# A change to a kernel

A Trainium2 kernel in raw Bass. Each change is traced through the code before it is run; then its result is given, and at the end why.

## The inputs

From the reference program:

~~~python
kernel_name = 'mk_gnn_ffn_d2_gnn_r16_5e4a3f'
~~~

The reference program's inputs, by name, type and shape:

~~~text
x: float32 [3125, 256]
src: int32 [53125]
dst: int32 [53125]
L0_gnn_Wl0: float32 [256, 512]
L0_gnn_bl0: float32 [512]
L0_gnn_Wr0: float32 [256, 512]
L0_gnn_gamma0: float32 [512]
L0_gnn_beta0: float32 [512]
L0_gnn_Wl1: float32 [512, 512]
L0_gnn_bl1: float32 [512]
L0_gnn_Wr1: float32 [512, 512]
L0_gnn_gamma1: float32 [512]
L0_gnn_beta1: float32 [512]
L0_gnn_Wl2: float32 [512, 256]
L0_gnn_bl2: float32 [256]
L0_gnn_Wr2: float32 [512, 256]
L0_gnn_gamma2: float32 [256]
L0_gnn_beta2: float32 [256]
L0_ffn_W_fx: float32 [256, 512]
L0_ffn_b_fx: float32 [512]
L0_ffn_W_x: float32 [256, 512]
L0_ffn_b_x: float32 [512]
L0_ffn_W_slice: float32 [64, 64]
L0_ffn_b_slice: float32 [64]
L0_ffn_W_q: float32 [64, 64]
L0_ffn_W_k: float32 [64, 64]
L0_ffn_W_v: float32 [64, 64]
L0_ffn_W_out: float32 [512, 256]
L0_ffn_b_out: float32 [256]
L0_ffn_temperature: float32 [1, 8, 1, 1]
L1_gnn_W1: float32 [256, 256]
L1_gnn_b1: float32 [256]
L1_gnn_W2: float32 [256, 256]
L1_gnn_b2: float32 [256]
L1_gnn_a: float32 [1]
L1_ffn_Wr: float32 [256, 8]
L1_ffn_br: float32 [8]
L1_ffn_ln_g: float32 [8, 256]
L1_ffn_ln_b: float32 [8, 256]
L1_ffn_W1: float32 [8, 256, 1024]
L1_ffn_b1: float32 [8, 1024]
L1_ffn_W2: float32 [8, 1024, 256]
L1_ffn_b2: float32 [8, 256]
~~~

## The kernel

This version passes the check below. Parts that the changes do not touch are left out, as marked.

~~~python
import concourse.bass as bass
from concourse import mybir
from contextlib import ExitStack, contextmanager
P = 128
N = 3125
EDGES = 53125
F = 256
HID = 512
T = -(-N // P)
TAIL = N - (T - 1) * P
BT = 5
NB = T // BT
BC = BT * P
HB = BC // 2
# ... lines 15 to 21 left out
EPS = 1e-5
# ... lines 23 to 25 left out
EXPERTS, EH = 8, 1024
# ... lines 27 to 33 left out
ALU, ACT, AX = mybir.AluOpType, mybir.ActivationFunctionType, mybir.AxisListType
class Order:
    def __init__(self, eng, sem):
        self.eng, self.sem, self.base, self.n, self.turn, self.per = eng, sem, 0, 0, None, 0
    def mark(self, ins):
        ins.then_inc(self.sem, 1)
        self.n += 1
    def settle(self):
        if self.turn is None:
            self.eng.wait_ge(self.sem, self.base + self.n)
        else:
            self.eng.wait_ge(self.sem, self.turn * self.per + (self.base + self.n))
    @contextmanager
    def loop(self, count, per):
        self.base, self.n = self.base + self.n, 0
        with self.eng.Fori(0, count) as i:
            self.turn, self.per = i, per
            yield i
            assert self.n == per, (self.n, per)
        self.base, self.n, self.turn = self.base + count * per, 0, None
    @contextmanager
    def loop_from(self, first, end, per):
        self.base, self.n = self.base + self.n - first * per, 0
        with self.eng.Fori(first, end) as i:
            self.turn, self.per = i, per
            yield i
            assert self.n == per, (self.n, per)
        self.base, self.n, self.turn = self.base + end * per, 0, None
def build(nc, x, src, dst, w, out):
    ctx = ExitStack()
    with ctx:
# ... lines 65 to 70 left out
        def runs(ap, **k):
            return ap.rearrange("p (a b) -> p a b", **k)
# ... lines 73 to 81 left out
        harena = sb("harena", [P, 12864])
        tarena = sb("tarena", [P, 4 * T * P])
        xrows = sb("xrows", [P, T, F])
        wl = sb("wl", [P, 2048])
        wr = sb("wr", [P, 2048])
        feat = sb("feat", [P, 4, BC])
        late = sb("late", [P, T * P])
        wxs = sb("wxs", [P, 2, HID])
        ident = sb("ident", [P, P])
        ident16 = sb("ident16", [P, P], fp16)
        ones = sb("ones", [P, P])
        ones16 = sb("ones16", [P, P], fp16)
        tri = sb("tri", [P, P])
        ln_st = sb("ln_st", [P, T, 6])
        ln_mv = sb("ln_mv", [P, T, 2])
        ln_r = sb("ln_r", [P, T])
        ln_s = sb("ln_s", [P, T])
# ... lines 99 to 103 left out
        amax = sb("amax", [P, T])
        sc = sb("sc", [P, 4])
        sc1 = sb("sc1", [1, 4])
        slice_bias = sb("slice_bias", [1, HID])
        chunk = [ring[:, :].bitcast(fp16)[:, q * BT * BC:(q + 1) * BT * BC].rearrange("p (s c) -> p s c", s=BT)
# ... lines 109 to 116 left out
        ps = ctx.enter_context(nc.psum_tensor("ps", [P, 8, 512], fp32))
# ... lines 118 to 146 left out
        urow = feat[:, 2:4, :].rearrange("p a b -> p (a b)").rearrange("p (t c) -> p t c", c=F)
# ... lines 148 to 159 left out
        hrec = harena[:, 11824:11824 + 3 * HEADS].rearrange("p (s h) -> p s h", s=3)
        bout = harena[:, 9472:9472 + F]
        bias_rep = harena[:, 11848:11848 + HID]
        weight_sum = late[:, 2600:2600 + HID]
        zero_row = harena[0:1, 9728:9728 + HID]
        wout = wl[0:DH, :].rearrange("p (h o) -> p h o", h=HEADS)
        wfx = wr[:, 0:1024].rearrange("p (d c) -> p d c", d=2)
        wconv = [wr[:, 1024 + k * 512:1536 + k * 512].rearrange("p (d c) -> p d c", d=2) for k in range(2)]
        bconv = [late[:, k * F:(k + 1) * F] for k in range(2)]
# ... lines 169 to 175 stand in the diff
            conv_halves.append((runs(h16[:, c0:c0 + T * (F + 2)], a=T), runs(h16[:, c0 + T * (F + 2):c0 + T * (2 * F + 2)], a=T)))
        wsquare = late[:, 530:532]
        wnorm = late[:, 532:534]
        wroute = late[:, 600:600 + 2 * EXPERTS].rearrange("p (d e) -> p d e", d=2)
        broute = late[0:1, 616:616 + EXPERTS]
        evec_in = late[0:96, 640:640 + P]
        evec = late[:, 768:768 + 96]
        xn = runs(tarena[:, T * F:2 * T * F], a=T)
        got = [runs(tarena[:, k * T * F:(k + 1) * T * F], a=T) for k in range(2)]
        w1e = [ring[:, s * 4096:s * 4096 + 2048].rearrange("p (d h) -> p d h", d=2) for s in range(2)]
        w2e = [ring[:, s * 4096 + 2048:(s + 1) * 4096].rearrange("p (k o) -> p k o", k=EK) for s in range(2)]
        hT = [harena[:, s * 2048:(s + 1) * 2048].rearrange("p (k n) -> p k n", k=EK) for s in range(2)]
        xin = [runs(harena[:, 4096 + s * CT * F:4096 + (s + 1) * CT * F], a=CT) for s in range(2)]
        xeT = [runs(harena[:, 5120 + s * 2 * CAP:5120 + (s + 1) * 2 * CAP], a=2) for s in range(2)]
        yrow = [runs(harena[:, 6144 + s * CT * F:6144 + (s + 1) * CT * F], a=CT) for s in range(2)]
# ... lines 191 to 198 stand in the diff
        trash_i = harena[:, 9920:9921].bitcast(i32)
        rank, total, ends, starts = (harena[:, 9928 + k * EXPERTS:9928 + (k + 1) * EXPERTS] for k in range(4))
        chunks_i = harena[:, 9960:9960 + EXPERTS].bitcast(i32)
        chunk_no_i = harena[0:1, 9968:9968 + CHUNKS].bitcast(i32)
        chunk_no, chunk_of = harena[0:1, 10000:10000 + CHUNKS], harena[0:1, 10032:10032 + CHUNKS]
        passed = harena[0:1, 10064:10064 + CHUNKS * EXPERTS].rearrange("p (c e) -> p c e", c=CHUNKS)
        consts_ready, filled, edges_in, x_in, zero_ready, zeroed, vec_in = map(sem, (
            "consts_ready", "filled", "edges_in", "x_in", "zero_ready", "zeroed", "vec_in"))
        fold_in, fold_pe, fold_dve = map(sem, ("fold_in", "fold_pe", "fold_dve"))
# ... lines 208 to 210 left out
        chunk_in = [sem(f"chunk_in{q}") for q in range(NB)]
        chunk_used = [sem(f"chunk_used{q}") for q in range(NB)]
        wr_in, wl_in, wr1_in, wl1_in, w2_in = map(sem, ("wr_in", "wl_in", "wr1_in", "wl1_in", "w2_in"))
        dve_order, pool_order = sem("dve_order"), sem("pool_order")
        ln_var, ln_std, bn_done = map(sem, ("ln_var", "ln_std", "bn_done"))
# ... lines 216 to 222 left out
        deg, degdone = fresh("agg0", "deg", "degdone")
# ... lines 224 to 228 left out
        c_ones, c_square, c_norm, c_sum, c_deg, c_hi, c_read, c_h, c_x = fresh(
            "conv", "ones", "squares", "norms", "squares_summed", "degrees", "hi", "sums_read", "hidden", "x")
        r_rows, r_tps, r_tcp, r_lg, r_lgc = fresh("route", "rows", "transposed", "copied", "logits", "logits_copied")
        r_dve, r_pe, r_act, r_trash = fresh("route", "dve", "pe", "act", "trash")
        e_vec_out, tok_zeroed, e_xn, tok_sorted = fresh("expert", "vectors_stored", "rows_zeroed", "rows", "rows_sorted")
# ... lines 234 to 267 left out
        def before(i):
            return 2 if i >= 1 else 1
        DIMS = [(2, 4), (4, 4), (4, 2)]
        PASSES = [1, 2, 1]
        FIRST = [0, NB, 3 * NB, 4 * NB]
        @block.sync
        def _(sp):
# ... lines 275 to 280 left out
            sp.dma_start(xrows[:, 0:T - 1, :], x[0:(T - 1) * P, :].rearrange("(t p) d -> p t d", p=P)).then_inc(x_in, 16)
            sp.dma_start(xrows[0:TAIL, T - 1, :], x[(T - 1) * P:N, :]).then_inc(x_in, 16)
# ... lines 283 to 295 left out
            with sp.Fori(0, NG // LOOK - 1) as i:
                for s in range(LOOK):
                    sp.wait_ge(compared, LOOK * i + (s + 1))
                    sp.dma_start(krow[:, s, :], key_rows[bass.ds(i * (LOOK * GE) + (s + LOOK) * GE, GE)].partition_broadcast(P)).then_inc(krow_in[s], 16)
            sp.wait_ge(scattered, NG * GQ * 16)
            def load_chunks(table, b, done):
                for q in range(NB):
                    sp.wait_ge(chunk_used[q], done)
                    sp.dma_start(chunk_flat[q], table[:, bass.ds(b, 1), q * BT * BC:(q + 1) * BT * BC].rearrange("p o e -> p (o e)")).then_inc(chunk_in[q], 16)
# ... lines 305 to 313 left out
            for q in range(NB):
                sp.wait_ge(chunk_used[q], FIRST[3] + 4 * NB + 1)
            sp.wait_ge(r_act, 2)
            for k0, k1, c0 in ((0, EK, 0), (EK, EK + 2, 64), (EK + 2, EV, 80)):
                sp.dma_start(evec_rows[:, :, k0:k1].rearrange("e p k -> p e k"),
                             evec[:, c0:c0 + EXPERTS * (k1 - k0)].rearrange("p (e k) -> p e k", e=EXPERTS), allow_slow_non_contiguous=True).then_inc(e_vec_out, 16)
            sp.wait_ge(e_vec_out, 16 * 3)
            sp.wait_ge(r_dve, 3)
            def load_rows(c, s):
# ... lines 323 to 327 left out
                sp.dma_start(xin[s], tok_in[bass.ds(c * CAP, CAP), :].rearrange("(i p) d -> p i d", p=P)).then_inc(e_in[s], 16)
# ... lines 329 to 332 left out
            def store_chunk(c, s):
                sp.dma_start(tok_out[bass.ds(c * CAP, CAP), :].rearrange("(i p) d -> p i d", p=P), yrow[s]).then_inc(y_out[s], 16)
# ... lines 335 to 358 left out
        def _(pool):
# ... lines 360 to 425 left out
            rows, tps = conv[0:2]
# ... lines 427 to 449 left out
        def _(act):
            def wait(s, value):
                act.wait_ge(s, value)
                if not isinstance(value, int):
                    act.nop(nofuse=True)
# ... lines 455 to 471 left out
            def ln_sqrt(k):
                wait(ln_var, k)
                nc.scalar.activation(ln_s[:, :], ln_r[:, :], ACT.Sqrt).then_inc(ln_std, 1)
            def bn_sqrt(k, n):
                wait(ln_var, k)
                nc.scalar.activation(bn_k[:, 1, 0:n], bn_k[:, 0, 0:n], ACT.Sqrt).then_inc(ln_std, 1)
            def products_done(l, b, fo, nfo):
                _, _, _, _, _, rps, rdone = ent[l]
                wait(rps, b * nfo + (fo + 2))
# ... lines 481 to 484 left out
            wait(vec_in, 16 * 9)
            wait(zeroed, 16 * (NB + 1))
            wait(tok_zeroed, 16 * 3)
            wait(fold_dve, 5)
            rows, hi, lo, tps, tcopied, rps, rdone = ent[0]
            hh, _ = halves(F)
            with act.Fori(0, NB) as b:
                for i in range(BT):
                    wait(rows, b * BT + (i + 1))
                    nc.scalar.activation(hh[:, bass.ds(b * BT + i, 1), :], urow[:, i:i + 1, :], ACT.Copy, scale=LN_SCALE).then_inc(hi, 1)
                wait(tps, b + 2)
                wait(rps, b * 4 + 1)
                nc.scalar.activation(feat[:, 0:2, :], ps[:, 0:4, :].rearrange("p (f k) c -> p f (k c)", f=2)[:, :, 0:BC], ACT.Copy).then_inc(tcopied, 1)
                for fo in range(4):
                    products_done(0, b, fo, 4)
            with act.Fori(0, NB) as b:
                for q in range(NB):
                    store, s = astore[q % 2], q % 2
                    wait(ad_out[s], b * (16 * (3 - s)) + 16 * (q // 2 + 1))
                    for i in range(BT):
                        n = q * BT + i
                        wait(ad_ps, b * (NB * BT) + (n + 1))
                        nc.scalar.activation(store[:, i, :], ps16[:, 6 + n % 2, 0:BC], ACT.Copy).then_inc(ad_sb, 1)
                    wait(ad_sb, b * (NB * BT) + ((q + 1) * BT + 1))
                    act.dma_start(ad[:, q, bass.ds(b * (BT * BC), BT * BC)], store.rearrange("p i c -> p (i c)")).then_inc(ad_out[s], 16)
            bn_sqrt(2, 4)
            for l in (1, 2):
                rows, hi, lo, tps, tcopied, rps, rdone = ent[l]
                nfo = DIMS[l][1]
                hh, _ = halves(HID)
                wait(bn_done, l)
                if l == 1:
                    wait(sc_ready, 1)
                with act.Fori(0, NB) as b:
                    wait(tps, b * BT + 1)
                    wait(rps, b * nfo + 1)
                    for f in range(4):
                        nc.scalar.activation(feat[:, f, :], tfeat[:, f, nodes(b)], ACT.Relu,
                                             bias=bn_k[:, 3, f:f + 1], scale=bn_k[:, 0, f:f + 1]).then_inc(rows, 1)
                    for i in range(BT):
                        wait(tps, b * BT + (i + 2))
                        t = bass.ds(b * BT + i, 1)
                        if l == 1:
                            nc.scalar.activation(hh[:, t, :], ps[:, i % 4:i % 4 + 1, :], ACT.Copy, scale=sc[:, 0:1]).then_inc(hi, 1)
# ... lines 529 to 532 left out
                if l == 2:
                    hh, _ = halves(F)
                    wait(sc_ready, 2)
                    with act.Fori(0, T) as t:
                        nc.scalar.activation(hh[:, bass.ds(t, 1), :], stage_rows[:, bass.ds(t, 1), :], ACT.Copy, scale=sc[:, 0:1]).then_inc(tcopied, 1)
                bn_sqrt(2 + l, nfo)
            rows, lo, tps = ent[3]
            wait(bn_done, 3)
            with act.Fori(0, NB) as b:
                wait(tps, b * BT + 1)
                for f in range(2):
                    nc.scalar.activation(feat[:, f, :], tfeat[:, f, nodes(b)], ACT.Relu,
                                         bias=bn_k[:, 3, f:f + 1], scale=bn_k[:, 0, f:f + 1]).then_inc(rows, 1)
# ... lines 546 to 550 left out
            def transposed_copy(b, i, tps, tcp, bank, columns, base=0):
                wait(tps, b * BT + (base + BT + i + 1))
                nc.scalar.activation(columns, ps[:, bank, 0:F].rearrange("p (f c) -> p f c", f=2), ACT.Copy).then_inc(tcp, 1)
            def f_copy(t, i):
                wait(f_tps, t + 1)
                nc.scalar.activation(feat[:, 0:2, i * P:(i + 1) * P], ps[:, 7, 0:F].rearrange("p (f c) -> p f c", f=2), ACT.Copy).then_inc(f_tcp, 1)
            def f_exps(t, i):
                wait(f_sub, t + 2)
                nc.scalar.activation(logit[:, i % 3, :], logit[:, i % 3, :], ACT.Exp).then_inc(f_exp, 1)
            def f_weights(t, i):
                wait(f_used, t + (BT + 1))
                nc.scalar.activation(tfeat[:, :, bass.ds(t * P, P)], ps[:, 2 + i % 2, :].rearrange("p (k c) -> p k c", k=4), ACT.Copy).then_inc(f_swc, 1)
            three_stages(act.Fori(1, NB), f_copy, f_exps, f_weights)
            wait(f_dve, 6)
            nc.scalar.activation(att, att, ACT.Exp, scale=DH ** -0.5).then_inc(f_act, 1)
            wait(f_swc, T + 2)
            with act.Fori(0, NB) as b:
                for i in range(BT):
                    wait(f_rps, b * BT + (i + 1))
                    nc.scalar.activation(feat[:, :, i * P:(i + 1) * P], tfeat[:, :, bass.ds(b * BC + i * P, P)], ACT.Copy).then_inc(f_slot, 1)
            ln_sqrt(6)
            wait(c_sum, 1)
            nc.scalar.activation(wnorm, ps[:, 7, 200:202], ACT.Sqrt, scale=float(F)).then_inc(c_norm, 1)
            def conv_rows(k):
                _, tps, tcp, xps, hi, _ = conv
                def copy(t, i):
                    wait(tps, t + (k * T + BT + 1))
                    nc.scalar.activation(feat[:, 0:2, i * P:(i + 1) * P], ps[:, i % 2, 0:F].rearrange("p (f c) -> p f c", f=2), ACT.Copy).then_inc(tcp, 1)
                def high(t, i):
                    wait(xps, t + (k * T + 1))
                    nc.scalar.activation(conv_halves[0][0][:, bass.ds(t, 1), 0:F], ps[:, 2 + i % 2, 0:F].unsqueeze(1), ACT.Copy, scale=sc[:, 0:1]).then_inc(hi, 1)
                wait(sc_ready, 3 + k)
                three_stages(act.Fori(1, NB), copy, high, nothing)
            for c in range(4):
                if c == 0:
                    wait(c_ones, 2)
                if c % 2 == 0:
                    conv_rows(c // 2)
                    with act.Fori(0, NB) as b:
                        wait(c_deg, b + (c // 2 * NB + 1))
# ... lines 591 to 601 stand in the diff
            nc.scalar.activation(evec, ps[:, 6, 0:96], ACT.Copy).then_inc(r_act, 1)
            with act.Fori(0, CHUNKS // 2) as g:
                for s in range(2):
                    for k in range(EK):
                        wait(e_hps, g * (2 * EK) + (s * EK + k + 1))
                        nc.scalar.activation(hT[s][:, k, :], ps[:, k % 4, 0:CAP], ACT.Gelu, bias=evc[s][:, k:k + 1]).then_inc(e_gelu, 1)
        @block.vector
        def _(dve):
            o = Order(dve, dve_order)
            V = nc.vector
# ... lines 612 to 617 left out
            def step(ins):
                o.mark(ins)
                o.settle()
# ... lines 621 to 640 left out
            V.reciprocal(rtemp[0:1, :], temp_row).then_inc(fold_dve, 1)
            dve.wait_ge(fold_pe, 1)
            V.tensor_copy(wxT.rearrange("p h d -> p (h d)"), ps[0:DH, 1:5, :].rearrange("p k c -> p (k c)")).then_inc(fold_dve, 1)
            dve.wait_ge(fold_pe, 2)
            V.tensor_copy(rtemp, ps[:, 7, 0:HEADS]).then_inc(fold_dve, 1)
            dve.wait_ge(fold_pe, 3)
            dve.wait_ge(fold_dve, 3)
            o.mark(V.tensor_tensor(bias_raw.rearrange("p (h g) -> p h g", h=HEADS), ps[0:1, 7, :].rearrange("p (h g) -> p h g", h=HEADS),
                                   bsl_row.unsqueeze(1).to_broadcast([1, HEADS, G]), ALU.add))
            for d in range(2):
                V.tensor_tensor(wxs[:, d, :].rearrange("p (h g) -> p h g", h=HEADS), ps[:, 5 + d, :].rearrange("p (h g) -> p h g", h=HEADS),
                                rtemp.unsqueeze(2).to_broadcast([P, HEADS, G]), ALU.mult).then_inc(fold_dve, 1)
# ... lines 653 to 672 stand in the diff
                return V.tensor_scalar(dst_ap, rows[:, bass.ds(t, 1), :].rearrange("p o c -> p (o c)"), ln_mv[:, bass.ds(t, 1), 0], ln_r[:, bass.ds(t, 1)],
                                       ALU.subtract, ALU.mult)
            def half_scale(k, cols):
                V.tensor_reduce(sc[:, 2:3], amax[:, 0:cols], AX.X, ALU.max).then_inc(sc_col, 1)
                dve.wait_ge(sc_row, k)
                step(V.tensor_reduce(sc1[:, 0:1], ps[0:1, 7, 0:P], AX.X, ALU.max))
                step(V.tensor_scalar(sc1[:, 1:2], sc1[:, 0:1], 1e-30, None, ALU.max))
                V.tensor_scalar(sc1[:, 2:3].bitcast(i32), sc1[:, 1:2].bitcast(i32), 0x7F800000, None, ALU.bitwise_and).then_inc(sc_pow, 1)
                dve.wait_ge(sc_all, k)
                step(V.tensor_scalar(sc[:, 1:2], ps[:, 7, P:P + 1], 2.0 ** -13, None, ALU.mult))
                V.reciprocal(sc[:, 0:1], sc[:, 1:2]).then_inc(sc_ready, 1)
# ... lines 684 to 703 left out
            rows, hi, lo, tps, tcopied, rps, rdone = ent[0]
            hh, hl = halves(F)
            with o.loop_from(1, NB + 1, 2 * LOOK) as i:
# ... lines 707 to 709 left out
                for k in range(BT):
                    normalized(urow[:, k, :], i * BT + (k - BT)).then_inc(rows, 1)
                edges_of(i, False)
                for k in range(BT):
                    dve.wait_ge(hi, i * BT + (k + 2 - BT))
                    t = bass.ds(i * BT + (k - BT), 1)
                    V.scalar_tensor_tensor(out=hl[:, t, :], in0=urow[:, k:k + 1, :], scalar=LN_SCALE, in1=hh[:, t, :],
                                           op0=ALU.mult, op1=ALU.subtract).then_inc(lo, 1)
            with o.loop_from(NB + 1, NG // LOOK, 2 * LOOK) as i:
                edges_of(i, False)
            for l in range(3):
                nfi, nfo = DIMS[l]
                np_ = PASSES[l]
                mean, ops, odone = agg[l]
# ... lines 724 to 726 left out
                def aggregated(b, width):
                    if l == 0:
                        dve.wait_ge(deg, b + 1)
# ... lines 730 to 732 left out
                        V.reciprocal(deginv[:, nodes(b)], deginv[:, nodes(b)]).then_inc(degdone, 1)
# ... lines 734 to 736 left out
                    for k in range(np_):
                        dve.wait_ge(chunk_used[NB - 1], b * np_ + (FIRST[l] + k + 2))
                        for j in range(2):
                            V.scalar_tensor_tensor(out=two(feat[:, 2 * k + j, :]), in0=ps[:, 2 * j:2 * j + 2, 0:HB], scalar=inv,
                                                   in1=two(deginv[:, nodes(b)]), op0=ALU.mult, op1=ALU.mult).then_inc(mean, 1)
                    for fo in range(nfo):
                        if l < 2:
                            dve.wait_ge(ops, b * nfo + (fo + 2))
                            k = 4 + 2 * (fo % 2)
                            V.tensor_tensor(two(tfeat[:, fo, nodes(b)]), ps[:, k:k + 2, 0:HB], two(tfeat[:, fo, nodes(b)]), ALU.add).then_inc(odone, 1)
                        else:
                            dve.wait_ge(mean, b * 2 + (fo + 3))
                            V.tensor_tensor(tfeat[:, fo, nodes(b)], feat[:, fo, :], tfeat[:, fo, nodes(b)], ALU.add).then_inc(odone, 1)
# ... lines 750 to 762 left out
                V.tensor_scalar(bn_k[:, 0, 0:nfo], bn_mv[:, 0:nfo, 1], EPS, None, ALU.add).then_inc(ln_var, 1)
                dve.wait_ge(ln_std, 2 + l)
# ... lines 765 to 767 left out
                V.tensor_tensor(bn_k[:, 3, 0:nfo], vec[l][:, 2, 0:nfo], bn_k[:, 1, 0:nfo], ALU.subtract).then_inc(bn_done, 1)
                if l == 0:
# ... lines 770 to 774 left out
                    rows, hi, lo, tps, tcopied, rps, rdone = ent[1]
                    hh, hl = halves(HID)
# ... lines 777 to 779 left out
                    with dve.Fori(0, NB) as b:
                        for i in range(BT):
                            dve.wait_ge(hi, b * BT + (i + 2))
                            t = bass.ds(b * BT + i, 1)
                            V.scalar_tensor_tensor(out=hl[:, t, :], in0=ps[:, i % 4:i % 4 + 1, :], scalar=sc[:, 0:1], in1=hh[:, t, :],
                                                   op0=ALU.mult, op1=ALU.subtract).then_inc(lo, 1)
                elif l == 1:
                    rows, hi, lo, tps, tcopied, rps, rdone = ent[2]
                    with dve.Fori(0, NB) as b:
                        for i in range(BT):
                            dve.wait_ge(hi, b * BT + (i + 2))
                            V.tensor_reduce(amax[:, bass.ds(b * BT + i, 1)], ps[:, i % 4, 0:F], AX.X, ALU.max,
                                            apply_absolute_value=True).then_inc(lo, 1)
                    dve.wait_ge(lo, T + 1)
                    half_scale(2, T)
                    hh, hl = halves(F)
                    dve.wait_ge(sc_ready, 2)
                    with dve.Fori(0, T) as t:
                        dve.wait_ge(tcopied, t + 2)
                        V.scalar_tensor_tensor(out=hl[:, bass.ds(t, 1), :], in0=stage_rows[:, bass.ds(t, 1), :], scalar=sc[:, 0:1],
                                               in1=hh[:, bass.ds(t, 1), :], op0=ALU.mult, op1=ALU.subtract).then_inc(lo, 1)
                else:
                    rows, lo, tps = ent[3]
                    with dve.Fori(0, NB) as b:
                        for i in range(BT):
                            dve.wait_ge(tps, b * BT + (i + 2))
                            t = bass.ds(b * BT + i, 1)
                            V.tensor_tensor(xrows[:, t, :], ps[:, i % 4:i % 4 + 1, 0:F], xrows[:, t, :], ALU.add).then_inc(lo, 1)
# ... lines 808 to 810 left out
            dve.sem_inc(c_read, BT)
            dve.sem_inc(conv[5], 1)
            dve.sem_inc(r_lgc, 1)
            dve.sem_inc(e_y, 2)
            dve.wait_ge(ent[3][1], T + 1)
            dve.wait_ge(chunk_used[NB - 1], FIRST[3] + 1)
            V.memset(zero_row, 0.0).then_inc(f_zero, 1)
            layernorm_stats(5)
            def f_normal(t, i):
                dve.wait_ge(f_used, t + 1)
                normalized(urow[:, i, :], t).then_inc(f_rows, 1)
            def f_shift(t, i):
# ... lines 823 to 826 left out
                V.tensor_tensor(logit[:, s, :].rearrange(H8, h=HEADS), logit[:, s, :].rearrange(H8, h=HEADS),
                                hmax[:, s, :].unsqueeze(2).to_broadcast([P, HEADS, G]), ALU.subtract).then_inc(f_sub, 1)
# ... lines 829 to 846 left out
            V.reciprocal(rnorm, rnorm).then_inc(f_dve, 1)
# ... lines 848 to 857 left out
            V.tensor_tensor(a4, lg4, hmax[0:DH, 0, :].unsqueeze(2).to_broadcast([DH, HEADS, G]), ALU.subtract).then_inc(f_dve, 1)
# ... lines 859 to 871 left out
            with dve.Fori(0, NB) as b:
                for i in range(BT):
                    dve.wait_ge(f_rps, b * BT + (BT + i + 1))
                    t = bass.ds(b * BT + i, 1)
                    V.tensor_tensor(xrows[:, t, :], ps[:, i % 4:i % 4 + 1, 0:F], xrows[:, t, :], ALU.add).then_inc(f_x, 1)
            dve.wait_ge(f_x, T + 1)
            layernorm_stats(6)
            for hh, _ in conv_halves:
                V.memset(hh[:, :, F:F + 2], 1.0).then_inc(c_ones, 1)
# ... lines 881 to 886 left out
            step(V.tensor_copy(amax[:, 0:1], wnorm[:, 0:1]))
            half_scale(3, 1)
            def conv_normal(t, i):
                dve.wait_ge(conv[1], t + 1)
                normalized(urow[:, i, :], t).then_inc(conv[0], 1)
            def conv_low(k):
                hh, hl = conv_halves[0]
                def low(t, i):
                    dve.wait_ge(conv[4], t + (k * T + 1))
# ... lines 896 to 901 stand in the diff
                if c == 2:
                    o.settle()
                    step(V.tensor_scalar(amax[:, :], amax[:, :], wnorm[:, 1:2], None, ALU.mult))
# ... lines 905 to 911 stand in the diff
                    if c % 2 == 0:
                        dve.nop(nofuse=True)
                        V.reciprocal(rdeg, rdeg).then_inc(c_deg, 1)
                        dve.wait_ge(c_deg, b + (c // 2 * NB + 1))
                    else:
                        step(V.reciprocal(rdeg, rdeg))
                    if c % 2 == 0:
                        hh, hl = conv_halves[1]
                        for i in range(BT):
                            dve.wait_ge(c_hi, b * BT + (c // 2 * T + i + 1))
                            t = bass.ds(b * BT + i, 1)
# ... lines 923 to 962 stand in the diff
                return ap.unsqueeze(2).to_broadcast([P, T, EXPERTS])
            for top, sel in ((top1, sel1), (top2, sel2)):
                step(V.tensor_reduce(top, lgt, AX.X, ALU.max))
                step(V.tensor_tensor(pri, lgt, each(top), ALU.is_equal))
                step(V.tensor_tensor(pri, pri, rank.unsqueeze(1).to_broadcast([P, T, EXPERTS]), ALU.mult))
                step(V.tensor_reduce(first, pri, AX.X, ALU.max))
                step(V.tensor_tensor(sel, pri, each(first), ALU.is_equal))
                if sel is sel1:
                    step(V.scalar_tensor_tensor(out=lgt, in0=sel, scalar=-3e38, in1=lgt, op0=ALU.mult, op1=ALU.add))
            V.tensor_tensor(gate2, top2, top1, ALU.subtract).then_inc(r_dve, 1)
# ... lines 973 to 979 left out
            V.tensor_tensor(picked, sel1, sel2, ALU.add).then_inc(r_dve, 1)
# ... lines 981 to 1004 left out
            V.tensor_scalar(ids, chunk_of, float(EXPERTS - 1), None, ALU.min).then_inc(r_dve, 1)
# ... lines 1006 to 1045 left out
        def _(pe):
            M = nc.tensor.matmul
# ... lines 1048 to 1066 left out
            M(ps[:, 7, 0:HEADS], ones[0:1, :], rtemp[0:1, :], start=True, stop=True).then_inc(fold_pe, 1)
# ... lines 1068 to 1084 left out
            rows, hi, lo, tps, tcopied, rps, rdone = ent[0]
            pe.wait_ge(wr_in, 16)
            pe.wait_ge(fold_dve, 5)
            with pe.Fori(0, NB) as b:
                pe.wait_ge(rows, b * BT + BT)
# ... lines 1090 to 1097 left out
            def aggregate(l, b, k, width, at_rows=None):
                n = b * PASSES[l] + (FIRST[l] + k)
                hh, hl = halves(width)
                if l == 0:
                    pe.wait_ge(agg[0][2], b * 4 + 1)
                for q in range(NB):
                    pe.wait_ge(chunk_in[q], n * 16 + 16)
                    order = [(s, f) for s in range(BT) for f in range(2)]
                    for s, f in (sorted(order, key=lambda sf: sf[1]) if q == 0 else order):
                        t = q * BT + s
                        if l == 0 and f == 0:
                            pe.wait_ge(ad_sb, b * (NB * BT) + (t if t >= 2 else 1))
                            for j in range(BT):
                                ins = nc.tensor.transpose(ps16[:, 6 + t % 2, j * P:(j + 1) * P], chunk[q][:, j, s * P:(s + 1) * P], ident16[:, :])
# ... lines 1112 to 1121 stand in the diff
                            for h in range(2):
                                ins = M(ps[:, 2 * f + h, 0:HB], part[:, t, (2 * k + f) * P:(2 * k + f + 1) * P], chunk[q][:, s, h * HB:(h + 1) * HB],
                                        start=(t == 0 and part is hh), stop=(t == T - 1 and part is hl))
                    ins.then_inc(chunk_used[q], 1)
            def mean_products(l, b, nfi, nfo):
                mean, ops, odone = agg[l]
                pe.wait_ge(mean, (b + 1) * (2 * PASSES[l]) + 2)
                if l == 0:
                    pe.wait_ge(degdone, b + 2)
                    pe.wait_ge(ad_sb, (b + 1) * (NB * BT) + 1)
# ... lines 1132 to 1139 left out
            def half_scale(k):
                pe.wait_ge(sc_col, k)
                M(ps[0:1, 7, 0:P], sc[:, 2:3], ident[:, :], start=True, stop=True).then_inc(sc_row, 1)
                pe.wait_ge(sc_pow, k)
                M(ps[:, 7, P:P + 1], ones[0:1, :], sc1[:, 2:3], start=True, stop=True).then_inc(sc_all, 1)
# ... lines 1145 to 1153 left out
            rows, hi, lo, tps, tcopied, rps, rdone = ent[1]
            pe.wait_ge(wr1_in, 16)
            pe.wait_ge(sc_ready, 1)
            with pe.Fori(0, NB) as b:
                pe.wait_ge(rows, b * 4 + 4)
# ... lines 1159 to 1171 left out
            rows, hi, lo, tps, tcopied, rps, rdone = ent[2]
            pe.wait_ge(w2_in, 32)
            pe.wait_ge(agg[1][2], NB * 4 + 1)
            with pe.Fori(0, NB) as b:
                pe.wait_ge(rows, b * 4 + 4)
# ... lines 1177 to 1187 left out
            rows, lo, tps = ent[3]
            pe.wait_ge(agg[2][0], NB * 2 + 2)
            with pe.Fori(0, NB) as b:
                pe.wait_ge(rows, b * 2 + 2)
# ... lines 1192 to 1199 left out
            pe.sem_inc(r_tps, BT)
# ... lines 1201 to 1205 left out
            M(ps[:, 0, :], ones[0:1, :], slice_bias[:, :], start=True, stop=True).then_inc(f_lg, 1)
# ... lines 1207 to 1212 left out
            def f_logits(t, i):
                pe.wait_ge(f_tcp, t + 2)
                pe.wait_ge(f_sub, t + (2 - before(i)))
# ... lines 1216 to 1218 left out
            def f_tokens(t, i):
                pe.wait_ge(f_sw, t + 1)
                pe.wait_ge(f_swc, t + (3 - before(i)))
# ... lines 1222 to 1230 left out
            M(ps[0:DH, 6, :], ones[:, 0:DH], weight_sum, start=True, stop=True).then_inc(f_pe, 1)
# ... lines 1232 to 1272 left out
            def turned(b, i, rows, tps, tcp, base=0):
                pe.wait_ge(rows, b * BT + (base + i + 1))
                pe.wait_ge(tcp, b * BT + (base + max(i - 1, 0) + 1))
                for f in range(2):
                    ins = nc.tensor.transpose(ps[:, i % 2, f * P:(f + 1) * P], urow[:, i, f * P:(f + 1) * P], ident[:, :])
                ins.then_inc(tps, 1)
            def conv_rows(k):
                rows, tps, tcp, xps, _, lo = conv
                def turn(t, i):
                    pe.wait_ge(rows, t + (k * T + 1))
                    pe.wait_ge(tcp, t + (k * T + 2 - before(i)))
                    for f in range(2):
                        ins = nc.tensor.transpose(ps[:, i % 2, f * P:(f + 1) * P], urow[:, i, f * P:(f + 1) * P], ident[:, :])
                    ins.then_inc(tps, 1)
                def product(t, i):
                    pe.wait_ge(tcp, t + (k * T + 2))
                    pe.wait_ge(lo, t + (k * T + 2 - before(i)))
                    for d in range(2):
                        ins = M(ps[:, 2 + i % 2, 0:F], feat[:, d, i * P:(i + 1) * P], wconv[k][:, d, :], start=(d == 0), stop=(d == 1))
                    ins.then_inc(xps, 1)
                three_stages(pe.Fori(1, NB), turn, product, nothing)
# ... lines 1294 to 1330 stand in the diff
            M(ps[:, 4, 0:T * EXPERTS], tri[:, :], flat, start=True, stop=True)
            M(ps[:, 5, 0:T * EXPERTS], ones[:, :], flat, start=True, stop=True).then_inc(r_pe, 1)
            pe.wait_ge(r_dve, 5)
            pe.wait_ge(r_act, 2)
            def turn_rows(c, s):
                pe.wait_ge(e_in[s], c)
                for i in range(CT):
                    for d in range(2):
                        ins = nc.tensor.transpose(ps[:, 6 + s, d * CAP + i * P:d * CAP + (i + 1) * P], xin[s][:, i, d * P:(d + 1) * P], ident[:, :])
# ... lines 1340 to 1387 left out
~~~

## The check

Each version is built for the chip and then run in the instruction-level simulator with its race detector on. The run must end, and the outputs must be finite and agree with the reference within bounds. A version can fail by a data race, a semaphore race, a deadlock, NaN or inf, wrong values, a read of memory that it has not written, or a refusal by the build. The simulator fills memory that was never written with NaN and refuses most reads of bytes that still belong to an earlier tile.

## Change 1, to the kernel above

~~~diff
--- before.py
+++ after.py
@@ -169,7 +169,7 @@
         slope = late[:, 512:513]
         rdeg = late[:, 520:520 + BT]
         rows2 = tarena[:, 0:T * F].rearrange("p (t c) -> p t c", t=T)
-        zrows, negrows, urows = (runs(tarena[:, (T + k * BT) * F:(T + (k + 1) * BT) * F], a=BT) for k in range(3))
+        zrows, negrows, urows = (runs(harena[:, k * BT * F:(k + 1) * BT * F], a=BT) for k in range(3))
         conv_halves = []
         for k in range(2):
             c0 = k * T * (2 * F + 2)
@@ -191,8 +191,9 @@
         b2e = [harena[:, 7168 + s * F:7168 + (s + 1) * F] for s in range(2)]
         evc = [harena[:, 7680 + s * EV:7680 + (s + 1) * EV] for s in range(2)]
         ids = harena[0:1, 7712:7712 + CHUNKS].bitcast(i32)
-        lgt, pri, sel1, sel2, picked, count, place, seg_start = (
-            harena[:, 8000 + k * T * EXPERTS:8000 + (k + 1) * T * EXPERTS].rearrange("p (t e) -> p t e", t=T) for k in range(8))
+        lgt = late[:, 1540:1540 + T * EXPERTS].rearrange("p (t e) -> p t e", t=T)
+        pri, sel1, sel2, picked, count, place, seg_start = (
+            harena[:, 8000 + k * T * EXPERTS:8000 + (k + 1) * T * EXPERTS].rearrange("p (t e) -> p t e", t=T) for k in range(7))
         top1, top2, gate1, gate2, first, trash = (harena[:, 9600 + k * T:9600 + (k + 1) * T] for k in range(6))
         slot_at, slot_in, slot_out = (harena[:, 9760 + k * 2 * T:9760 + (k + 1) * 2 * T].rearrange("p (k t) -> p k t", k=2) for k in range(3))
         slot_in, slot_out = slot_in.bitcast(i32), slot_out.bitcast(i32)
@@ -591,11 +592,13 @@
                         for i in range(BT):
                             nc.scalar.activation(conv_halves[1][0][:, bass.ds(b * BT + i, 1), 0:F], ps[:, i, 0:F].unsqueeze(1),
                                                  ACT.Copy, scale=rdeg[:, i:i + 1]).then_inc(c_hi, 1)
-            ln_sqrt(7)
             with act.Fori(0, NB) as b:
-                for i in range(BT):
-                    transposed_copy(b, i, r_tps, r_tcp, i % 2, feat[:, 0:2, i * P:(i + 1) * P])
-            ln_sqrt(8)
+                blk = bass.ds(b * BT, BT)
+                for k in range(2):
+                    wait(ln_var, b * 2 + (7 + k))
+                    nc.scalar.activation(ln_s[:, blk], ln_r[:, blk], ACT.Sqrt).then_inc(ln_std, 1)
+                for i in range(BT):
+                    transposed_copy(b, i, r_tps, r_tcp, 5 + i % 2, feat[:, 0:2, i * P:(i + 1) * P])
             wait(r_dve, 1)
             nc.scalar.activation(gate2, gate2, ACT.Exp).then_inc(r_act, 1)
             wait(r_pe, 1)
@@ -653,20 +656,22 @@
             o.settle()
             o.mark(V.tensor_tensor(slice_bias[:, :].rearrange("p (h g) -> p h g", h=HEADS), bias_raw.rearrange("p (h g) -> p h g", h=HEADS),
                                    rtemp[0:1, :].unsqueeze(2).to_broadcast([1, HEADS, G]), ALU.mult))
+            def norm_variance(tiles):
+                st = [ln_st[:, tiles, j] for j in range(6)]
+                mean, var = ln_mv[:, tiles, 0], ln_mv[:, tiles, 1]
+                o.mark(V.tensor_tensor(mean, st[1], st[4], ALU.add))
+                o.mark(V.tensor_tensor(ln_r[:, tiles], st[1], st[4], ALU.subtract))
+                o.mark(V.tensor_tensor(var, st[2], st[5], ALU.add))
+                o.settle()
+                o.mark(V.tensor_scalar(mean, mean, 0.5, None, ALU.mult))
+                step(V.scalar_tensor_tensor(out=ln_s[:, tiles], in0=ln_r[:, tiles], scalar=0.25, in1=ln_r[:, tiles], op0=ALU.mult, op1=ALU.mult))
+                step(V.scalar_tensor_tensor(out=var, in0=var, scalar=1.0 / F, in1=ln_s[:, tiles], op0=ALU.mult, op1=ALU.add))
+                V.tensor_scalar(ln_r[:, tiles], var, EPS, None, ALU.add).then_inc(ln_var, 1)
             def layernorm_stats(k, rows=xrows):
                 with o.loop(T, 1) as t:
                     o.mark(V.bn_stats(ln_st[:, bass.ds(t, 1), :].rearrange("p o s -> p (o s)"), rows[:, bass.ds(t, 1), :].rearrange("p o c -> p (o c)")))
                 o.settle()
-                st = [ln_st[:, :, j] for j in range(6)]
-                mean, var = ln_mv[:, :, 0], ln_mv[:, :, 1]
-                o.mark(V.tensor_tensor(mean, st[1], st[4], ALU.add))
-                o.mark(V.tensor_tensor(ln_r[:, :], st[1], st[4], ALU.subtract))
-                o.mark(V.tensor_tensor(var, st[2], st[5], ALU.add))
-                o.settle()
-                o.mark(V.tensor_scalar(mean, mean, 0.5, None, ALU.mult))
-                step(V.scalar_tensor_tensor(out=ln_s[:, :], in0=ln_r[:, :], scalar=0.25, in1=ln_r[:, :], op0=ALU.mult, op1=ALU.mult))
-                step(V.scalar_tensor_tensor(out=var, in0=var, scalar=1.0 / F, in1=ln_s[:, :], op0=ALU.mult, op1=ALU.add))
-                V.tensor_scalar(ln_r[:, :], var, EPS, None, ALU.add).then_inc(ln_var, 1)
+                norm_variance(slice(0, T))
                 dve.wait_ge(ln_std, k)
                 step(V.reciprocal(ln_r[:, :], ln_s[:, :]))
             def normalized(dst_ap, t, rows=xrows):
@@ -896,6 +901,12 @@
                     V.scalar_tensor_tensor(out=hl[:, bass.ds(t, 1), :], in0=ps[:, 2 + i % 2, 0:F].unsqueeze(1), scalar=sc[:, 0:1],
                                            in1=hh[:, bass.ds(t, 1), 0:F], op0=ALU.mult, op1=ALU.subtract).then_inc(conv[5], 1)
                 return low
+            def edge_means(b, c):
+                step(V.tensor_scalar(rdeg, rdeg, sc[:, 1:2], None, ALU.mult))
+                for i in range(BT):
+                    V.scalar_tensor_tensor(out=zrows[:, i, :], in0=ps[:, i, 0:F], scalar=rdeg[:, i:i + 1], in1=bconv[c // 2],
+                                           op0=ALU.mult, op1=ALU.add).then_inc(c_read, 1)
+                dve.wait_ge(c_read, b * BT + (c * T + 2 * BT))
             dve.wait_ge(sc_ready, 3)
             three_stages(dve.Fori(1, NB), conv_normal, nothing, conv_low(0))
             for c in range(4):
@@ -905,7 +916,9 @@
                     half_scale(4, T)
                     dve.wait_ge(sc_ready, 4)
                     three_stages(dve.Fori(1, NB), nothing, nothing, conv_low(1))
-                with o.loop(NB, {0: 1, 1: 5, 2: 1, 3: 11}[c]) as b:
+                if c == 3:
+                    break
+                with o.loop(NB, (1, 5, 1)[c]) as b:
                     blk = bass.ds(b * BT, BT)
                     dve.wait_ge(chunk_used[NB - 1], b + (FIRST[3] + c * NB + 2))
                     step(V.tensor_scalar(rdeg, ps[:, 0:BT, F], 1.0, None, ALU.max))
@@ -923,40 +936,55 @@
                             V.scalar_tensor_tensor(out=hl[:, t, :], in0=ps[:, i, 0:F].unsqueeze(1), scalar=rdeg[:, i:i + 1], in1=hh[:, t, 0:F],
                                                    op0=ALU.mult, op1=ALU.subtract).then_inc(c_read, 1)
                     else:
-                        step(V.tensor_scalar(rdeg, rdeg, sc[:, 1:2], None, ALU.mult))
-                        for i in range(BT):
-                            V.scalar_tensor_tensor(out=zrows[:, i, :], in0=ps[:, i, 0:F], scalar=rdeg[:, i:i + 1], in1=bconv[c // 2],
-                                                   op0=ALU.mult, op1=ALU.add).then_inc(c_read, 1)
-                        dve.wait_ge(c_read, b * BT + (c * T + 2 * BT))
-                        if c == 3:
-                            for i in range(BT):
-                                o.mark(normalized(urows[:, i, :], b * BT + i))
-                            o.settle()
-                            step(V.tensor_tensor(zrows, zrows, urows, ALU.add))
+                        edge_means(b, c)
                         step(V.tensor_scalar(negrows, zrows, 0.0, slope, ALU.min, ALU.mult))
-                        if c == 1:
-                            V.scalar_tensor_tensor(out=rows2[:, blk, :], in0=zrows, scalar=0.0, in1=negrows, op0=ALU.max, op1=ALU.add).then_inc(c_h, 1)
-                            dve.wait_ge(c_h, b + 1)
-                            o.mark(V.tensor_reduce(amax[:, blk], rows2[:, blk, :], AX.X, ALU.max, apply_absolute_value=True))
-                        else:
-                            step(V.scalar_tensor_tensor(out=zrows, in0=zrows, scalar=0.0, in1=negrows, op0=ALU.max, op1=ALU.add))
-                            V.tensor_tensor(xrows[:, blk, :], xrows[:, blk, :], zrows, ALU.add).then_inc(c_x, 1)
+                        V.scalar_tensor_tensor(out=rows2[:, blk, :], in0=zrows, scalar=0.0, in1=negrows, op0=ALU.max, op1=ALU.add).then_inc(c_h, 1)
+                        dve.wait_ge(c_h, b + 1)
+                        o.mark(V.tensor_reduce(amax[:, blk], rows2[:, blk, :], AX.X, ALU.max, apply_absolute_value=True))
+            def block_norm(b, rows, k):
+                blk = bass.ds(b * BT, BT)
+                for i in range(BT):
+                    t = bass.ds(b * BT + i, 1)
+                    o.mark(V.bn_stats(ln_st[:, t, :].rearrange("p o s -> p (o s)"), rows[:, t, :].rearrange("p o c -> p (o c)")))
+                o.settle()
+                norm_variance(blk)
+                dve.wait_ge(ln_std, b * 2 + (7 + k))
+                dve.nop(nofuse=True)
+                step(V.reciprocal(ln_r[:, blk], ln_s[:, blk]))
+            def router_logits(t0, n):
+                dve.wait_ge(r_lg, n)
+                V.tensor_copy(lgt[:, bass.ds(t0, BT), :], ps[:, 7, 0:BT * EXPERTS].rearrange("p (t e) -> p t e", t=BT)).then_inc(r_lgc, 1)
+            def output_block(b):
+                blk = bass.ds(b * BT, BT)
+                dve.wait_ge(chunk_used[NB - 1], b + (FIRST[3] + 3 * NB + 2))
+                step(V.tensor_scalar(rdeg, ps[:, 0:BT, F], 1.0, None, ALU.max))
+                step(V.reciprocal(rdeg, rdeg))
+                edge_means(b, 3)
+                for i in range(BT):
+                    o.mark(normalized(urows[:, i, :], b * BT + i))
+                o.settle()
+                step(V.tensor_tensor(zrows, zrows, urows, ALU.add))
+                step(V.tensor_scalar(negrows, zrows, 0.0, slope, ALU.min, ALU.mult))
+                step(V.scalar_tensor_tensor(out=zrows, in0=zrows, scalar=0.0, in1=negrows, op0=ALU.max, op1=ALU.add))
+                V.tensor_tensor(xrows[:, blk, :], xrows[:, blk, :], zrows, ALU.add).then_inc(c_x, 1)
+                dve.wait_ge(c_x, b + 1)
+                block_norm(b, xrows, 0)
+                for i in range(BT):
+                    dve.wait_ge(r_tps, b * BT + (i + 1))
+                    normalized(urow[:, i, :], b * BT + i).then_inc(r_rows, 1)
+                    o.mark(normalized(rows2[:, bass.ds(b * BT + i, 1), :].rearrange("p o c -> p (o c)"), b * BT + i))
+                o.settle()
+                block_norm(b, rows2, 1)
+                for i in range(BT):
+                    normalized(xn[:, bass.ds(b * BT + i, 1), :].rearrange("p o c -> p (o c)"), b * BT + i, rows2).then_inc(e_xn, 1)
+            o.settle()
+            output_block(0)
+            with o.loop_from(1, NB, 40) as b:
+                output_block(b)
+                router_logits(b * BT - BT, b)
+            router_logits(T - BT, NB)
+            dve.wait_ge(r_lgc, NB + 1)
             dve.wait_ge(c_x, NB)
-            layernorm_stats(7)
-            with o.loop(NB, BT) as b:
-                for i in range(BT + 2):
-                    if i < BT:
-                        dve.wait_ge(r_tps, b * BT + (i + 1))
-                        normalized(urow[:, i, :], b * BT + i).then_inc(r_rows, 1)
-                        o.mark(normalized(rows2[:, bass.ds(b * BT + i, 1), :].rearrange("p o c -> p (o c)"), b * BT + i))
-                    if i >= 2:
-                        dve.wait_ge(r_lg, b * BT + (i - 1))
-                        V.tensor_copy(lgt[:, bass.ds(b * BT + i - 2, 1), :].rearrange("p o e -> p (o e)"), ps[:, 2 + i % 2, 0:EXPERTS]).then_inc(r_lgc, 1)
-            o.settle()
-            layernorm_stats(8, rows2)
-            with dve.Fori(0, T) as t:
-                normalized(xn[:, bass.ds(t, 1), :].rearrange("p o c -> p (o c)"), t, rows2).then_inc(e_xn, 1)
-            dve.wait_ge(r_lgc, T + 1)
             for e in range(EXPERTS):
                 o.mark(V.memset(rank[:, e:e + 1], float(EXPERTS - e)))
             def each(ap):
@@ -1112,10 +1140,13 @@
                             ins.then_inc(ad_ps, 1)
                             if t == 0:
                                 pe.wait_ge(degdone, b + 1)
-                            for h in range(2):
-                                ins = M(ps[:, 4 + h, 0:HB], ones16[:, :], chunk[q][:, s, h * HB:(h + 1) * HB], start=(t == 0), stop=(t == T - 1))
-                            if t == T - 1:
-                                ins.then_inc(deg, 1)
+                            if s == 0:
+                                for j in range(BT):
+                                    for h in range(2):
+                                        ins = M(ps[:, 4 + h, 0:HB], ones16[:, :], chunk[q][:, j, h * HB:(h + 1) * HB],
+                                                start=(t + j == 0), stop=(t + j == T - 1))
+                                if q == NB - 1:
+                                    ins.then_inc(deg, 1)
                         if t == 0:
                             pe.wait_ge(agg[l][0], b * (2 * PASSES[l]) + (2 * k + f + 1))
                         for part in (hh, hl):
@@ -1294,37 +1325,51 @@
             pe.wait_ge(f_x, T + 1)
             pe.wait_ge(c_square, 2)
             M(ps[:, 7, 200:202], ones[:, :], wsquare, start=True, stop=True).then_inc(c_sum, 1)
+            def conv_sums(b, c):
+                hh, hl = conv_halves[c % 2]
+                for q in range(NB):
+                    pe.wait_ge(chunk_in[q], b * 16 + 16 * (FIRST[3] + c * NB + 1))
+                    order = [(s, i) for s in range(BT) for i in range(BT)]
+                    for s, i in (sorted(order, key=lambda si: si[1]) if q == 0 else order):
+                        t = q * BT + s
+                        if t == 0:
+                            pe.wait_ge(c_read, b * BT + (c * T + i + 1))
+                        lhs = chunk[q][:, s, i * P:(i + 1) * P]
+                        M(ps[:, i, 0:F + 1], lhs, hh[:, t, 0:F + 1], start=(t == 0), stop=False)
+                        ins = M(ps[:, i, 0:F], lhs, hl[:, t, :], start=False, stop=(t == T - 1))
+                    ins.then_inc(chunk_used[q], 1)
             for c in range(4):
-                hh, hl = conv_halves[c % 2]
                 if c % 2 == 0:
                     half_scale(3 + c // 2)
                     conv_rows(c // 2)
                     pe.wait_ge(conv[5], (c // 2 + 1) * T + 1)
-                with pe.Fori(0, NB) as b:
-                    for q in range(NB):
-                        pe.wait_ge(chunk_in[q], b * 16 + 16 * (FIRST[3] + c * NB + 1))
-                        order = [(s, i) for s in range(BT) for i in range(BT)]
-                        for s, i in (sorted(order, key=lambda si: si[1]) if q == 0 else order):
-                            t = q * BT + s
-                            if t == 0:
-                                pe.wait_ge(c_read, b * BT + (c * T + i + 1))
-                            lhs = chunk[q][:, s, i * P:(i + 1) * P]
-                            M(ps[:, i, 0:F + 1], lhs, hh[:, t, 0:F + 1], start=(t == 0), stop=False)
-                            ins = M(ps[:, i, 0:F], lhs, hl[:, t, :], start=False, stop=(t == T - 1))
-                        ins.then_inc(chunk_used[q], 1)
+                if c < 3:
+                    with pe.Fori(0, NB) as b:
+                        conv_sums(b, c)
             pe.wait_ge(moe_w, 16 * 5)
-            pe.wait_ge(c_read, 4 * T + BT)
-            with pe.Fori(0, NB) as b:
+            def route(t0, n):
                 for i in range(BT + 1):
                     if i < BT:
-                        turned(b, i, r_rows, r_tps, r_tcp)
+                        pe.wait_ge(r_rows, t0 + (i + 1))
+                        pe.wait_ge(r_tcp, t0 + (i + 2 - before(i)))
+                        for f in range(2):
+                            ins = nc.tensor.transpose(ps[:, 5 + i % 2, f * P:(f + 1) * P], urow[:, i, f * P:(f + 1) * P], ident[:, :])
+                        ins.then_inc(r_tps, 1)
                     if i >= 1:
                         j = i - 1
-                        pe.wait_ge(r_tcp, b * BT + (j + 2))
-                        pe.wait_ge(r_lgc, b * BT + (max(j - 1, 0) + 1))
+                        pe.wait_ge(r_tcp, t0 + (j + 2))
+                        if j == 0:
+                            pe.wait_ge(r_lgc, n)
+                        logits = ps[:, 7, j * EXPERTS:(j + 1) * EXPERTS]
                         for d in range(2):
-                            M(ps[:, 2 + j % 2, 0:EXPERTS], feat[:, d, j * P:(j + 1) * P], wroute[:, d, :], start=(d == 0), stop=False)
-                        M(ps[:, 2 + j % 2, 0:EXPERTS], ones[0:1, :], broute, start=False, stop=True).then_inc(r_lg, 1)
+                            M(logits, feat[:, d, j * P:(j + 1) * P], wroute[:, d, :], start=(d == 0), stop=False)
+                        ins = M(logits, ones[0:1, :], broute, start=False, stop=True)
+                ins.then_inc(r_lg, 1)
+            conv_sums(0, 3)
+            with pe.Fori(1, NB) as b:
+                conv_sums(b, 3)
+                route(b * BT - BT, b)
+            route(T - BT, NB)
             nc.tensor.transpose(ps[:, 6, 0:96], evec_in, ident[0:96, 0:96]).then_inc(r_pe, 1)
             pe.wait_ge(r_dve, 2)
             flat = picked.rearrange("p t e -> p (t e)")
~~~

### Trace

1. Hunks in order.
(a) `zrows, negrows, urows` move from tarena to harena 0..3840.
(b) `lgt` moves to late 1540..1740; the seven others stay in harena, each 200 columns lower, now from 8000 onward.
(c) ACT: per-block square roots on ln_var/ln_std 7..16, router copies from banks 5 and 6.
(d) DVE: `norm_variance(tiles)` is split out.
(e) DVE: `edge_means` is factored out.
(f) DVE: c == 3 leaves the loop; trip counts are (1, 5, 1).
(g) DVE: `block_norm`, `router_logits`, `output_block`, and a loop with 40 marks.
(h) PE: degree matmuls are grouped at s == 0, in banks 4 and 5.
(i) PE: `conv_sums` and `route`, with logits in bank 7, r_lg and r_lgc per block.

2. Hunk h. For each q the five j matmuls per half run at s == 0. `start=(t + j == 0)` holds once, at q = 0, j = 0. The stop comes at t = 20, j = 4, which is 24 = T-1. For q == 0 the order is sorted by f, so s = 0, f = 0 comes first. `pe.wait_ge(chunk_in[q], ...)` covers the whole chunk, so slots j = 1..4 are present. deg rises once per b, as before. Banks 4 and 5 hold only this group, since the transposes use 6 and 7; their next use, `mean_products`, waits degdone b+2. This hunk is sound.

3. Hunk d. With slice(0, T) the operands equal the old ones. With bass.ds(b*5, 5) they are [P, 5] views. The marks are 3 + 1 + 1 + 1 = 6, and the last op goes to ln_var.

4. Do the Order counts agree? `output_block`: two steps on rdeg, one in `edge_means`, five urows marks, three steps = 11. Each `block_norm`: 5 bn_stats + 6 + 1 reciprocal = 12, twice 24. The rows2 marks add 5. Total 40, the constant given to loop_from. For c == 1: rdeg, reciprocal, edge_means, negrows, amax = 5. For c == 0 and 2: 1.

5. Semaphores of the new pipeline. ln_var reaches 7 on block 0 and ACT waits b*2+7; ln_std 7 releases DVE. Block 4, k = 1 gives 16 on both. r_lgc starts at 1 by `dve.sem_inc(r_lgc, 1)`; route n = 1 waits 1, each `router_logits` adds one, and the final wait NB+1 = 6 is met after five. r_lg goes 1..5 against n = 1..5. DVE on block 1 waits r_tps 6..10; PE holds 5 from `pe.sem_inc(r_tps, BT)` and makes five in route(0, 1), after conv_sums(1, 3). That sum needs c_read from block 0's `edge_means`, already issued. No cycle appears. The r_tcp waits t0+1, t0+1, t0+2 match the old ones. What precedes the moe_w transfers is left out, so its earlier wait stays undecided.

6. PSUM in hunk i. Conv sums use banks 0..4, transposes 5 and 6, logits 7. PE overwrites bank 7 only after r_lgc n. The five logit groups run one after another, each closed before the next start, so a cleared bit in bank 7 costs nothing: the Trainium skill's PSUM page says a start clears bits, not data. The evec transpose into bank 6 follows the last `r_tcp` wait, t0+6, which covers the ACT read.

7. Hunk b: late 1540..1740 misses bconv (0..512), wroute (600..616), evec (768..864) and weight_sum (2600..3112). The move keeps `lgt` out of harena 8000 while convolution 3 still runs, which points at what fills harena then.

8. Hunk a. Who else owns harena 0..3840? conv_halves are cut from h16 at c0 = k*25*514 = 0 and 12850 halves. The line defining h16 is left out. Two pairs need 25700 halves = 12850 fp32 columns; harena has 12864, tarena only 12800 and holds rows2 at that time. With its name, h16 is the fp16 view of harena. conv_halves[0] hi is then 25*258 = 6450 halves, columns 0..3225, and its lo follows to 6425; conv_halves[1] is 6425..12850.

9. Which pair is live at c = 1 and c = 3? `hh, hl = conv_halves[c % 2]` gives pair 1 both times, so PE does not read pair 0 while zrows is written. PE's reads at c = 0 precede the sums whose chunk_used DVE waits for. So there is no race. At c = 3 pair 0 is dead, so urows is harmless as well.

10. Does pair 0 carry anything from before c = 1 into c = 2? Its values are rewritten: ACT `high` writes `conv_halves[0][0][:, ..., 0:F]`, DVE `low` writes hl. Both write 0:F only. Columns F:F+2 were set once, by `V.memset(hh[:, :, F:F+2], 1.0)` ahead of the c loop. The c == 2 branch is printed: settle, amax scaling, half_scale(4, T), sc_ready wait, three_stages. Nothing there restores the ones.

11. Locate them. The one for tile t is half 258t+256, the low half of fp32 column 129t+128. For t = 0 this is column 128, for t = 8 column 1160, both in zrows (0..1280). For t = 9 it is 1289 and for t = 18 it is 2450, both in negrows (1280..2560); t = 19 is 2579, beyond it. At c = 1, `edge_means` writes all of zrows and the next step all of negrows, on five blocks. So tiles 0..18 lose their ones.

12. What does c = 2 read? `M(ps[:, i, 0:F + 1], lhs, hh[:, t, 0:F + 1], ...)` uses half 256 as the degree addend. It now holds the low 16 bits of an fp32 result. Those are low mantissa bits, roughly uniform; about 1 in 32 has an all-ones fp16 exponent, which is inf or NaN. Zrows alone supplies 9*128 = 1152 such halves, about 36 bad ones. Every destination column contracts over all 128 partitions, and 0 times inf is NaN, so ps[:, i, F] is NaN throughout. The value columns 0:F stay clean.

13. Next comes `V.tensor_scalar(rdeg, ps[:, 0:BT, F], 1.0, None, ALU.max)`, then the reciprocal, which scales conv_halves[1]. The Trainium skill does not say whether max keeps a NaN. If it does, NaN reaches xrows and the output; if not, the degree becomes 1 and the means are wrong yet finite. NaN has still arisen on the way.

14. Weighing: counts, banks and semaphores of the new pipeline close. The certain fault on every schedule is the overwritten ones column, first met in the c = 2 degree sum. The forecast is NaN or inf, with finite wrong values as the alternative.

Verdict before the run: it produces NaN or inf (chance of passing: 4 in 100).

### Result

The version produced NaN or inf.

~~~text
NonfiniteError: harena has 6 nan elements, 0.018239299610894943%
~~~

## Trying a fix

Steps 10 to 12 found it: the message's 6 NaNs in harena are 0.01824% of 128*257 = 32896 elements, exactly `hh[:, t, 0:F + 1]`. `zrows` and `negrows` must miss the ones columns; pair 0's low half, harena 3225..6425, is fully rewritten before convolution 2 reads it.

~~~diff
--- before.py
+++ after.py
@@ -170,5 +170,5 @@
         rdeg = late[:, 520:520 + BT]
         rows2 = tarena[:, 0:T * F].rearrange("p (t c) -> p t c", t=T)
-        zrows, negrows, urows = (runs(harena[:, k * BT * F:(k + 1) * BT * F], a=BT) for k in range(3))
+        zrows, negrows, urows = (runs(harena[:, c0:c0 + BT * F], a=BT) for c0 in (3240, 4520, 0))
         conv_halves = []
         for k in range(2):
~~~

`zrows` and `negrows` now fill harena 3240..5800, past the high half with its ones and short of pair 1 at 6425. `urows`, first used in convolution 3 when pair 0 is dead, keeps column 0. The existing `chunk_used` and `c_h` waits order the reuse, and no count changes. The remaining risk is a second fault that the NaN hid, such as a left-out owner of `late` 1540..1740 or the new per-block pipeline. Chance of passing: 85 in 100.

The patched version passed the check.

The pass confirms the cure: with scratch at 3240..5800 the ones survive until convolution 2 reads them. It was not run on a chip. No wait or count is added, and nothing of the change is given up. "must miss the ones columns" holds only for a repair by placement: writing the ones again before the c == 2 sums would be another place to mend. The sentence that `urows` "keeps column 0" is wrong: change 1 had it at harena 2560..3840, which would overlap the new `zrows`, and the patch moves it to 0..1280. The bounds rest on the left-out `h16`; no hunk was tested alone.

## Why change 1 failed

The rule comes from the code: a value written once must stay untouched until its last read, or be written again. Before the change these lines were protected because the scratch lay in `tarena[:, (T + k * BT) * F:(T + (k + 1) * BT) * F]`, away from the ones in `harena`. A chip would be harmed too (not run): the same bytes would enter the degree sum, so the divisor would be garbage even where it stayed finite.

The trace in hindsight. The forecast was right; steps 10 to 12 decided it. Step 1(f) misnames one thing: `(1, 5, 1)` are the marks per iteration given to `o.loop`, whose trip count stays `NB`; step 4 uses them correctly. Step 8's reading of the left-out `h16` is supported by the message and by the patched version's pass. Step 12's estimate of 1 in 32 gives about 4 bad halves among a tile's 128, against the 6 NaN counted. The check stopped at the matmul's input, so step 13's doubt whether `ALU.max` keeps a NaN stays open. The counts of steps 4 and 5 (11 + 24 + 5 = 40, `ln_std` up to 16) recompute correctly.

To carry over. When scratch buffers move onto another array's space, list the columns that array sets only once, such as an appended ones column, and check that no later pass reads them after the scratch has been written, unless they are written again first.
